# A change to a kernel

A Trainium2 kernel in raw Bass. Each change is traced through the code before it is run; then its result is given, and at the end why.

## The inputs

The reference program's inputs, by name, type and shape:

~~~text
x: float32 [50000, 128]
src: int32 [25000]
dst: int32 [25000]
edge_attr_16: float32 [25000, 16]
L0_gnn_W1: float32 [128, 256]
L0_gnn_b1: float32 [256]
L0_gnn_W2: float32 [256, 128]
L0_gnn_b2: float32 [128]
L1_gnn_w1l: float32 [128, 128]
L1_gnn_b1l: float32 [128]
L1_gnn_w1r: float32 [128, 128]
L1_gnn_w2l: float32 [128, 128]
L1_gnn_b2l: float32 [128]
L1_gnn_w2r: float32 [128, 128]
L2_gnn_lin_w: float32 [3, 128, 128]
L2_gnn_edge_w1: float32 [3, 16, 128]
L2_gnn_edge_b1: float32 [3, 128]
L2_gnn_edge_w2: float32 [3, 128, 128]
L2_gnn_edge_b2: float32 [3, 128]
L2_gnn_bias: float32 [3, 128]
L2_gnn_ln_w: float32 [3, 128]
L2_gnn_ln_b: float32 [3, 128]
L3_gnn_W_in: float32 [128, 128]
L3_gnn_a_src_in: float32 [2, 64]
L3_gnn_a_dst_in: float32 [2, 64]
L3_gnn_b_in: float32 [128]
L3_gnn_W_h: float32 [2, 128, 128]
L3_gnn_a_src_h: float32 [2, 2, 64]
L3_gnn_a_dst_h: float32 [2, 2, 64]
L3_gnn_b_h: float32 [2, 128]
L3_gnn_W_out: float32 [128, 128]
L3_gnn_a_src_out: float32 [2, 64]
L3_gnn_a_dst_out: float32 [2, 64]
L3_gnn_b_out: float32 [128]
~~~

## The kernel

This version passes the check below. Parts that the changes do not touch are left out, as marked.

~~~python
import concourse.bass as bass
from concourse import mybir
from contextlib import ExitStack
P = 128
N = 50000
E = 25000
D = 128
ED = 16
T = -(-E // P)
EP = T * P
QUADS = T // 4
QR = 4 * P
HALF = T // 2
NROW = EP + N
GW = D + 2
# ... lines 16 to 20 left out
CARRY_ROW = {1: 0, 2: 32, 3: 64, 4: 96}
FIRSTS = CARRY_ROW[3] + 1
# ... lines 23 to 25 left out
KINDS = ["X", "C1", "C2", "S1", "S2", "LA", "LA", "LB", "GA", "GA", "GA", "GZ"]
class Steps:
    def __init__(self, sem, order, by=1, start=0, stages=KINDS, turns=QUADS):
        self.sem, self.order, self.by, self.start, self.stages, self.turns = sem, order, by, start, stages, turns
    def at(self, stage, turn, step=None):
        names = self.order.get(self.stages[stage], ())
        before = self.turns * sum(len(self.order.get(k, ())) for k in self.stages[:stage])
        k = 0 if step is None else names.index(step) + 1
        return turn * (self.by * len(names)) + (self.start + self.by * (before + k))
    def last(self, stage, turn, step):
        return self.at(stage, turn, step) - self.by * len(self.order[self.stages[stage]])
def gnn_program(nc, a, out):
    f32, i32, bf16 = mybir.dt.float32, mybir.dt.int32, mybir.dt.bfloat16
    ALU, ACT, AX = mybir.AluOpType, mybir.ActivationFunctionType, mybir.AxisListType
    ds = bass.ds
    ctx = ExitStack()
    with ctx:
        def sb(name, shape, dt=f32):
            return ctx.enter_context(nc.sbuf_tensor(name, shape, dt))
# ... lines 45 to 48 left out
        TAB = {s: dram(f"table{s}", (NROW, D)) for s in (1, 2, 3, 4)}
        TAB.update({s: dram(f"table{s}", (EP, D)) for s in (5, 6, 7)})
        TAB.update({s: dram(f"table{s}", (NROW, GW)) for s in (8, 9, 10, 11)})
        XR = {s: dram(f"xrows{s}", (EP, D)) for s in (0, 2, 4, 7)}
# ... lines 53 to 71 left out
        WX = sb("WX", [P, 4, GW + 2])
# ... lines 73 to 76 left out
        rel, deg, wgcn, winv, wl2, dis2, te1, te2, te3, te4 = (
            sb(n, [P, T]) for n in ("rel", "deg", "wgcn", "winv", "wl2", "dis2", "te1", "te2", "te3", "te4"))
        idx_all, idx_l2, idx_dst, idx_x, idx_src = (
            sb(n, [P, T], i32) for n in ("idx_all", "idx_l2", "idx_dst", "idx_x", "idx_src"))
        relL = sb("relL", [1, T])
        cont = sb("cont", [1, T])
# ... lines 83 to 87 left out
        V = sb("V", [HALF, 6, 2, P])
        W4 = sb("W4", [HALF, 4, 2, P])
        HS = sb("HS", [HALF, 4, 2, P])
        ends = sb("ends", [HALF, 2, 12])
        rfa = sb("rfa", [4, T])
        rb = sb("rb", [2, T])
        crow = sb("crow", [4, T + 1])
        brow = sb("brow", [2, T + 1])
        cb = sb("cb", [HALF, 2, 4])
        G = sb("G", [P, T, GW])
# ... lines 98 to 114 stand in the diff
        OT = sb("OT", [P, QR])
        H1T = sb("H1T", [P, 2, QR])
        RO = sb("RO", [P, 4, GW])
        RB = sb("RB", [P, 4, D])
        stat = sb("stat", [P, 4, 6])
        mv = sb("mv", [P, 4, 2])
        sd, rs, nb = (sb(n, [P, 4]) for n in ("sd", "rs", "nb"))
# ... lines 122 to 126 left out
        Gf = G[:, :, :].rearrange("p t c -> p (t c)")
        def lend(at, *shape):
            size = 1
            for n in shape:
                size *= n
            v = Gf[:, at:at + size]
            return v if len(shape) == 1 else v.rearrange("p (x y) -> p x y", x=shape[0])
        ROOM = 6144
        PXT = [lend(b * ROOM, 4, D) for b in (0, 1)]
        PGN = [lend(b * ROOM + 512, 4, D) for b in (0, 1)]
        PTT = [lend(b * ROOM + 1024, QR) for b in (0, 1)]
        PHT = [lend(b * ROOM + 1536, 2, QR) for b in (0, 1)]
        PRO = [[lend(b * ROOM + 2560 + r * 520, 4, GW) for r in range(4)] for b in (0, 1)]
        PYT = [lend(b * ROOM + 4640, 4, D) for b in (0, 1)]
        PST = [lend(b * ROOM + 5152, 4, 6) for b in (0, 1)]
        PMV = [lend(b * ROOM + 5176, 4, 2) for b in (0, 1)]
        PSD = [lend(b * ROOM + 5184, 4) for b in (0, 1)]
        PRS = [lend(b * ROOM + 5188, 4) for b in (0, 1)]
        PNB = [lend(b * ROOM + 5192, 4) for b in (0, 1)]
        av = [lend(2 * ROOM + v * D, D) for v in range(8)]
        avt = lend(2 * ROOM + 8 * D, D)
        FILL = lend(2 * ROOM + 9 * D, 1000)
        raw2 = lend(2 * ROOM + 3000, 2, P + 2)[0:HALF].bitcast(i32)
        srcraw = lend(2 * ROOM + 4000, 2, P)[0:HALF].bitcast(i32)
        x2f = lend(2 * ROOM + 5000, 2, P + 2)[0:HALF]
        w_in, w_rest, w_sum = (lend(2 * ROOM + 6000 + k * 384, 3, D) for k in range(3))
        w_high, w_mid = (lend(2 * ROOM + 7200 + k * 192, 3, 64).bitcast(bf16) for k in (0, 1))
        b_in, b_rest, b_sum = (lend(2 * ROOM + 7600 + k * 384, 3, D)[0:3] for k in range(3))
        b_high, b_mid = (lend(2 * ROOM + 8800 + k * 192, 3, 64)[0:3].bitcast(bf16) for k in (0, 1))
# ... lines 156 to 162 stand in the diff
            return PS[:, b, 0:k * w].rearrange("p (j c) -> p j c", j=k)
        def sums_of(kind, h, j, w, rows=P):
            if kind in ONE_BANK:
                return PS[0:rows, 2 * h, j * D:j * D + D]
            return PS[0:rows, 2 * h + j % 2, (j // 2) * GW:(j // 2) * GW + w]
        def first_sums(kind, w):
            return PS[0:FIRSTS, 1 if kind in ONE_BANK else 5, 0:w]
        def all_sums(h, lo=0, hi=D):
            return PS[:, 2 * h:2 * h + 2, 0:2 * GW].rearrange("p b (k c) -> p k b c", k=2)[:, :, :, lo:hi]
        def by_bank(v):
            return v.rearrange("p (k b) c -> p k b c", b=2)
        def pair(b, w=GW):
# ... lines 175 to 191 left out
        e_split = Steps(sem("e_split"), {"E": ("high", "rest1", "mid", "rest2", "placed")}, 1, 0, ["E"], QUADS)
# ... lines 193 to 200 left out
        def psteps(name, order, by=1):
            return [Steps(sem(f"{name}{b}"), {"P": order}, by, 0, ["P"], PLAIN_TURNS) for b in (0, 1)]
        q_ld = psteps("q_ld", ("x",), 16)
        q_v = psteps("q_v", ("stats1", "aggr1", "rs1", "nb1", "h1b", "xb", "x1", "stats2", "aggr2", "rs2", "nb2",
                             "xc", "y", "yx", "stats3", "aggr3", "rs3", "nb3", "xo", "r8", "r9", "r10", "r11", "xf"))
        q_p = psteps("q_p", ("gT1", "h1a", "h1b", "t1", "gT2", "h2", "rA", "rB", "gT3", "h8", "r8", "h9", "r9",
                             "h10", "r10", "r11"))
        q_a = psteps("q_a", ("sd1", "half1", "g1", "gT1", "h1a", "t1", "sd2", "half2", "g2", "gT2", "h2", "rA", "sd3", "half3", "g3", "gT3",
                             "h8", "h9", "h10"))
        q_st = {t: psteps(f"q_st{t}_", (t,), 16) for t in ("t1", "t2", "t3", "t4", "t8", "t9", "t10", "t11", "out")}
        AGG = ("C1", "C2", "S1", "S2", "LA", "LB", "GA", "GZ")
# ... lines 212 to 220 stand in the diff
        carry = steps("carry", {k: four if k in CHAINED else ("firsts", "t0") for k in AGG})
        mprod = steps("mprod", {"LA": four, "LB": four, "GA": ("quad",), "GZ": ("quad",)}, 1, 4)
        own = steps("own", {k: ("rows",) for k in ("C1", "C2", "S1", "S2", "GA", "GZ")}, 16)
        xin = steps("xin", {k: ("rows",) for k in ("C2", "S2", "LB", "GZ")}, 16)
        eas = steps("eas", {k: ("attr",) for k in ("LA", "LB")}, 16)
        st_t = steps("st_t", {k: ("table",) for k in KINDS if k != "GZ"}, 16)
        st_x = steps("st_x", {k: ("rows",) for k in ("X", "C2", "S1", "S2", "LB")}, 16)
        st_o = [steps(f"st_o{j}", {"GZ": ("rows",)}, 16) for j in range(4)]
        vd = steps("vd", {
            "X": ("stats", "aggr", "rs", "nb"),
            "C1": ("own", "comb", "h1b"),
            "C2": ("own", "bias", "comb", "x", "stats", "aggr", "rs", "nb"),
            "S1": ("comb", "rB"),
            "S2": ("comb", "x", "stats", "aggr", "rs", "nb"),
            "LA": ("comb", "stats", "aggr", "rs", "nb"),
            "LB": ("comb", "stats", "aggr", "rs", "nb", "lnw", "lnb", "x", "stats2", "aggr2", "rs2", "nb2"),
            "GA": ("den", "comb", "dene", "rden", "norm"),
            "GZ": ("den", "comb", "dene", "rden", "norm", "bias", "x")})
        pd = steps("pd", {
            "C1": ("uT", "h1a", "h1b", "rows"), "S1": ("oT", "uT", "hT", "rA", "rB"), "S2": ("gT", "rows"),
            "LA": ("nT", "rows"), "LB": ("gT", "rows"), "GA": ("uT", "rows")}, 1, 4)
        ad = steps("ad", {
            "X": ("sd", "g"), "C1": ("uT", "h1a", "rows"), "C2": ("sd", "g"),
            "S1": ("oT", "uT", "hT", "rA"), "S2": ("sd", "g"),
            "LA": ("sd", "n"), "LB": ("sd", "n", "sd2", "g"),
            "GA": ("uT", "rows", "nv")})
        ad_t = steps("ad_t", {"S2": ("gT", "rows"), "LB": ("gT", "rows", "nv"), "LA": ("nT", "rows")})
        BEHIND = ("S2", "LB")
        LATE = ("LA", "GA")
        pd_e = steps("pd_e", {k: ("rT", "em") for k in ("LA", "LB")})
        ad_e = steps("ad_e", {k: ("rT",) for k in ("LA", "LB")})
        hself = steps("hself", {"GA": ("own",), "GZ": ("own",)})
# ... lines 253 to 256 left out
        ATTENTION = [s for s, k in enumerate(KINDS) if k in ("GA", "GZ")]
        OWN_SRC = {1: TAB[1], 2: TAB[2], 3: TAB[3], 4: SELF, 8: TAB[8], 9: TAB[9], 10: TAB[10], 11: TAB[11]}
        X_SRC = {2: XR[0], 4: XR[2], 7: XR[4], 11: XR[7]}
        X_DST = {0: XR[0], 2: XR[2], 3: SELF, 4: XR[4], 7: XR[7]}
        STAGES = list(enumerate(KINDS))
        LAST = QUADS - 1
        def quad_rows(t, Q):
            return t[ds(Q * QR, QR), :].rearrange("(j p) c -> p j c", p=P)
        def plain_rows(t, base):
            return t[ds(base, QR), :].rearrange("(p j) c -> p j c", j=4)
        def stage_stored(eng, s):
            for st in (st_t, st_x):
                if KINDS[s] in st.order:
                    eng.wait_ge(st.sem, st.at(s, LAST, st.order[KINDS[s]][-1]))
        def alone(eng, *waits):
            for _, value in waits:
                eng.compute_val(value)
            eng.wait_ge(c_pool, 13)
            for sm, value in waits:
                eng.wait_ge(sm, value)
# ... lines 277 to 307 left out
        def attention_middle(dve, v, link, s):
# ... lines 309 to 313 left out
            for j in range(4):
                dve.wait_ge(gat[j].sem, gat[j].at(s, LAST, "rows"))
            v.tensor_copy(ES[:, :, :], G[:, :, D:GW].rearrange("p t h -> p h t")).then_inc(m_v.sem, 1)
# ... lines 317 to 360 left out
            v.tensor_copy(PT[:, 2:4, :].rearrange("p k t -> p (k t)"), PS[:, 5, 0:2 * T]).then_inc(m_v.sem, 1)
        def attention_turns(pe, turn, s):
            mid = ATTENTION.index(s)
            pe.wait_ge(m_v.sem, m_v.at(0, mid, "es"))
            for k in range(6):
                for b in (0, 1):
                    c = 2 * k + b
                    row = (ES[:, k, :] if k < 2 else NV[:, k - 2, :])[:, HALF * b:HALF * b + HALF]
# ... lines 369 to 400 left out
        def _(sp):
# ... lines 402 to 416 left out
            def load_x(m, b):
                if not isinstance(m, int) or m:
                    alone(sp, (q_v[b].sem, q_v[b].last(0, m, "xo")))
                sp.dma_start(PXT[b], plain_rows(x, base(m, b))).then_inc(q_ld[b].sem, 16)
            def keep(m, b, name, ready, rows, to=None):
# ... lines 422 to 424 left out
                tab, shift = (out, 0) if name == "out" else (TAB[int(name[1:])], EP)
# ... lines 426 to 436 left out
            def load_attributes(m):
# ... lines 438 to 440 left out
                else:
                    sp.dma_start(ea_in[:, :, :],
                                 ea[ds(m * QR, QR), :].rearrange("(p j) c -> p j c", j=4)).then_inc(e_ld, 16)
            def plain(m):
# ... lines 445 to 449 left out
                keep_norm(m, 1, 1)
                keep_rows(m, 0, 1)
                if at < LAST:
                    alone(sp, (e_split.sem, e_split.at(0, m, "rest1")))
                    load_attributes(m + 1)
                keep_norm(m, 0, 2)
# ... lines 456 to 462 stand in the diff
                sp.dma_start(quad_rows(TAB[1], m), GN[:, :, :]).then_inc(st_t.sem, 16)
                alone(sp, (e_cp, m + 1))
                sp.dma_start(EAT[:, ds(m * QR, QR)], eat[:, :]).then_inc(e_st, 16)
                keep_rows(m, 1, 2)
                keep_attention(m, 0, (lambda: load_x(m + 1, 0)) if at < PLAIN_TURNS - 1 else None)
            load_attributes(0)
# ... lines 469 to 471 left out
            with sp.Fori(1, PLAIN_TURNS - 2) as m:
# ... lines 473 to 476 left out
            sp.wait_ge(e_st, 16 * QUADS)
            for s, kind in STAGES[1:]:
# ... lines 479 to 481 left out
                def load_attr(n):
                    alone(sp, (pd_e.sem, pd_e.at(s, n) if isinstance(n, int) and n == 0 else pd_e.last(s, n, "rT")))
                    sp.dma_start(eat[:, :], EAT[:, ds(quad(n) * QR, QR)]).then_inc(eas.sem, 16)
                def load(n):
                    first = isinstance(n, int) and n == 0
                    if kind in own.order:
                        used, step = {"S1": (pd, "oT")}.get(kind, (vd, "comb"))
                        sp.wait_ge(used.sem, used.at(s, n) if first else used.last(s, n, step))
                        w = GW if kind in hself.order else D
                        sp.dma_start(OWN[:, :, 0:w], quad_rows(OWN_SRC[s], quad(n))).then_inc(own.sem, 16)
                    if kind in xin.order:
                        sp.wait_ge(vd.sem, vd.at(s, n) if first else vd.last(s, n, "x"))
                        sp.dma_start(XIN[:, :, :], quad_rows(X_SRC[s], quad(n))).then_inc(xin.sem, 16)
                def store_x(n):
                    xstep = {"C2": "x", "S2": "x", "LB": "x"}.get(kind)
                    if xstep:
                        sp.wait_ge(vd.sem, vd.at(s, n, xstep))
                        sp.dma_start(quad_rows(X_DST[s], quad(n)), RB[:, :, :]).then_inc(st_x.sem, 16)
                def store(n):
                    astep, rows = {"C2": ("g", GN[:, :, :]), "C1": ("rows", RO[:, :, 0:D]),
                                   "S1": ("rA", RO[:, :, 0:D]), "S2": ("rows", RO[:, :, 0:D]),
                                   "LA": ("rows", RO[:, :, 0:D]), "LB": ("rows", RO[:, :, :]),
                                   "GA": ("rows", RO[:, :, :])}[kind]
                    done = ad_t if kind in ad_t.order else ad
                    sp.wait_ge(done.sem, done.at(s, n, astep))
                    sp.dma_start(quad_rows(TAB[s + 1], quad(n)), rows).then_inc(st_t.sem, 16)
                    if kind == "S1":
                        sp.wait_ge(vd.sem, vd.at(s, n, "rB"))
                        sp.dma_start(quad_rows(X_DST[s], quad(n)), RB[:, :, :]).then_inc(st_x.sem, 16)
                if kind == "GZ":
                    load(0)
                    with sp.Fori(0, LAST) as n:
                        load(n + 1)
                else:
                    behind = kind in BEHIND + LATE
                    def turn(n):
                        at = n if isinstance(n, int) else 1
                        if kind in eas.order and at < LAST - 2:
# ... lines 520 to 527 left out
                    if kind in eas.order:
# ... lines 529 to 532 left out
                    with sp.Fori(1, LAST - 2) as n:
# ... lines 534 to 537 left out
        def _(pool):
# ... lines 539 to 554 left out
                   allow_small_or_imprecise_dtypes=True).then_inc(c_pool, 1)
            g.iota(te1[:, :], [[P, T]], base=0, channel_multiplier=1,
                   allow_small_or_imprecise_dtypes=True).then_inc(c_pool, 1)
            g.memset(ea_last[:, :, :], 0.0).then_inc(c_pool, 1)
            fill2 = FILL[0:100, :].rearrange("p (a c) -> p a c", c=2)
            g.memset(fill2[:, :, 0:1], -1.0).then_inc(c_pool, 1)
            g.memset(fill2[:, :, 1:2], 0.0).then_inc(c_pool, 1)
# ... lines 562 to 569 stand in the diff
            pool.wait_ge(p_fill, 16)
            def node_scatter(n):
                for j in range(4):
                    if not isinstance(n, int) or n:
                        pool.wait_ge(n_sc[j], n * 16)
                g.tensor_copy(idx_slot[:, 0:4], idx_dst[:, ds(n * 4, 4)]).then_inc(n_idx, 1)
                g.tensor_copy(node_slot[:, :, :], node_val[:, ds(n * 4, 4), :]).then_inc(n_val, 1)
                alone(pool, (n_idx, n + 1), (n_val, n + 1))
                for j in range(4):
                    g.indirect_dma_start(NODE, bass.IndirectOffsetOnAxis(ap=idx_slot[:, j:j + 1], axis=0),
                                         node_slot[:, j, :], None, bounds_check=N - 1,
                                         oob_is_err=False).then_inc(n_sc[j], 16)
            def node_gather(n):
                g.tensor_copy(idx_slot[:, 0:4], idx_src[:, ds(n * 4, 4)]).then_inc(n_idx, 1)
                alone(pool, (n_idx, n + (QUADS + 1)))
                for j in range(4):
                    g.indirect_dma_start(node_slot[:, j, :], None, NODE,
                                         bass.IndirectOffsetOnAxis(ap=idx_slot[:, j:j + 1], axis=0)).then_inc(n_g[j], 16)
                for j in range(4):
                    pool.wait_ge(n_g[j], n * 16 + 16)
                g.tensor_copy(node_src[:, ds(n * 4, 4), :], node_slot[:, :, :]).then_inc(n_cp, 1)
                pool.wait_ge(n_cp, n + 1)
            def beside_plain(m):
                for j in range(4):
                    if not isinstance(m, int) or m:
                        pool.wait_ge(gat[j].sem, gat[j].at(0, m))
                g.tensor_copy(idx_slot[:, 4:8], idx_x[:, ds(m * 4, 4)]).then_inc(idxed.sem, 1)
                if isinstance(m, int) and m == 0:
                    pool.wait_ge(idxed.sem, 1)
# ... lines 599 to 605 stand in the diff
                rest = [e_rest[:, k, :].rearrange("p (j c) -> p j c", j=4) for k in (0, 1)]
                if not isinstance(m, int) or m:
                    pool.wait_ge(e_tr, m)
                def cutting(ins, name):
                    ins.then_inc(e_split.sem, 1)
                    alone(pool, (e_split.sem, e_split.at(0, m, name)))
                alone(pool, (e_ld, m * 16 + 16))
# ... lines 613 to 620 left out
            HALF_TURNS = QUADS // 2
# ... lines 622 to 624 left out
            with pool.Fori(1, HALF_TURNS) as m:
# ... lines 626 to 629 left out
            node_scatter(QUADS - 1)
            for j in range(4):
                pool.wait_ge(n_sc[j], 16 * QUADS)
            with pool.Fori(0, HALF_TURNS - 1) as m:
                beside_plain(m + (HALF_TURNS + 1))
                node_gather(m * 2)
                node_gather(m * 2 + 1)
# ... lines 637 to 673 stand in the diff
                    for h in (0, 1):
                        gh = G[:, ds(Q4, 4), 64 * h:64 * h + 64]
                        g.tensor_tensor(gh, gh, wide(PT[:, h, ds(Q4, 4)], 64), ALU.mult)
                    g.tensor_copy(G[:, ds(Q4, 4), D:GW],
                                  PT[:, 0:2, ds(Q4, 4)].rearrange("p h j -> p j h")).then_inc(mprod.sem, 1)
                def own_rows(n):
                    Q4 = n * (-4) + 4 * LAST
                    pool.wait_ge(own.sem, own.at(s, n, "rows"))
                    for h in (0, 1):
                        oh = OWN[:, :, 64 * h:64 * h + 64]
                        last = g.tensor_tensor(oh, oh, wide(PT[:, 2 + h, ds(Q4, 4)], 64), ALU.mult)
                    last.then_inc(hself.sem, 1)
                def scatter(n):
                    Q4 = n * (-4) + 4 * LAST
                    for j in range(4):
                        pool.wait_ge(st_o[j].sem, st_o[j].at(s, n))
                    g.tensor_copy(idx_slot[:, 0:4], idx_dst[:, ds(Q4, 4)]).then_inc(m_idx, 1)
                    alone(pool, (m_idx, n + 1), (vd.sem, vd.at(s, n, "x")))
                    for j in range(4):
                        g.indirect_dma_start(out, bass.IndirectOffsetOnAxis(ap=idx_slot[:, j:j + 1], axis=0),
# ... lines 694 to 700 left out
                if kind == "GZ":
                    scatter(0)
                with pool.Fori(2, LAST) as n:
                    messages(n + 1)
                    own_rows(n)
                    if kind == "GZ":
                        scatter(n - 1)
                own_rows(LAST)
                if kind == "GZ":
                    scatter(LAST - 1)
                    scatter(LAST)
            for j in range(4):
                pool.wait_ge(st_o[j].sem, 16 * QUADS)
        @block.vector
        def _(dve):
# ... lines 716 to 727 left out
            FI, A, last, cm0, lm1, lm0, lm = FI4[:, 0], A4[:, 0], V[:, 0], V[:, 1], V[:, 2], V[:, 3], V[:, 4]
# ... lines 729 to 822 left out
            for j in (3, 2, 1, 0):
                for i in range(j + 1, 5):
                    row = CARRY_ROW[i]
# ... lines 826 to 833 left out
            def norm_sums(q, m, b, x_, k):
                for j in range(4):
                    i = v.bn_stats(PST[b][:, j, :], x_[:, j, :])
                i.then_inc(q.sem, 1)
                alone(dve, (q.sem, q.at(0, m, f"stats{k}")))
# ... lines 839 to 841 left out
            def norm_coef(q, m, b, k):
                dve.wait_ge(q_a[b].sem, q_a[b].at(0, m, f"sd{k}"))
                v.reciprocal(PRS[b], PSD[b]).then_inc(q.sem, 1)
                dve.wait_ge(q.sem, q.at(0, m, f"rs{k}"))
# ... lines 846 to 852 left out
            def sums2(m, b):
                dve.wait_ge(q_p[b].sem, q_p[b].at(0, m, "t1"))
                step_b(m, b, v.tensor_tensor(PXT[b], PXT[b], bank(4 * b + 3), ALU.add), "x1")
                norm_sums(q_v[b], m, b, PXT[b], 2)
            def sums3(m, b):
# ... lines 858 to 860 left out
                step_b(m, b, v.tensor_tensor(PYT[b], bank(4 * b + 3), on4(b2l_r[:, :]), ALU.add), "y")
# ... lines 862 to 876 left out
            def attention(m, b, *tables):
                for t in tables:
# ... lines 879 to 884 left out
                    if t == 11:
                        alone(dve, (q_v[b].sem, q_v[b].at(0, m, "r11")))
                        v.tensor_tensor(PYT[b], PYT[b], PRO[b][1][:, :, 0:D], ALU.add).then_inc(q_v[b].sem, 1)
            def x_step(m, ins, name):
                ins.then_inc(vd.sem, 1)
                alone(dve, (vd.sem, vd.at(0, m, name)))
            def x_sums(m):
# ... lines 892 to 898 stand in the diff
                i.then_inc(vd.sem, 1)
            def x_coef(m):
                dve.wait_ge(ad.sem, ad.at(0, m, "sd"))
                x_step(m, v.reciprocal(rs[:, :], sd[:, :]), "rs")
                v.scalar_tensor_tensor(nb[:, :], mv[:, :, 0], -1.0, rs[:, :], ALU.mult, ALU.mult).then_inc(vd.sem, 1)
            def plain(m):
                at = m if isinstance(m, int) else 1
# ... lines 906 to 935 left out
            with dve.Fori(1, PLAIN_TURNS) as m:
# ... lines 937 to 939 left out
            dve.wait_ge(n_cp, QUADS)
# ... lines 941 to 944 left out
            link(v.tensor_tensor(idx_all[:, :], pos, te3[:, :], ALU.add))
            link(v.scalar_tensor_tensor(te3[:, :], te1[:, :], 1.0, te2[:, :], ALU.add, ALU.mult))
            link(v.tensor_tensor(idx_l2[:, :], pos, te3[:, :], ALU.add))
# ... lines 948 to 954 left out
            link(v.tensor_tensor(wl2[:, :], te4[:, :], te2[:, :], ALU.mult))
# ... lines 956 to 958 left out
            def select(s, n, h, j):
                Q4 = n * (-4) + 4 * LAST
                weight = {"C": wgcn, "S": winv}.get(KINDS[s][0])
                dve.wait_ge(agg.sem, agg.at(s, n, f"t{0 if j == 3 else j}") - 8)
                if j == 3:
                    v.tensor_tensor(LO[:, 4 * h:4 * h + 4, :], iota_row[:, :].unsqueeze(1).to_broadcast([P, 4, P]),
# ... lines 965 to 974 stand in the diff
                    i = v.tensor_scalar(to, iota_row[:, :], rel[:, ds(Q4 + j, 1)], None, ALU.is_equal)
                else:
                    i = v.tensor_scalar(to, iota_row[:, :], rel[:, ds(Q4 + j, 1)], weight[:, ds(Q4 + j, 1)],
                                        ALU.is_equal, ALU.mult)
                i.then_inc(sel.sem, 1)
            def messages(s, n, h):
# ... lines 981 to 988 stand in the diff
                    work()
                alone(dve, (vd.sem, vd.at(s, n, name)))
            def sums(s, n, x_, k="", w1_=(), w2_=()):
                for j in range(4):
                    i = v.bn_stats(stat[:, j, :], x_[:, j, :])
                step(s, n, i, "stats" + k, *w1_)
                for j in range(4):
                    i = v.bn_aggr(mv[:, j, :], stat[:, j, :])
# ... lines 997 to 999 left out
            def coef(s, n, k="", w1_=()):
                dve.wait_ge(ad.sem, ad.at(s, n, "sd" + k))
                step(s, n, v.reciprocal(rs[:, :], sd[:, :]), "rs" + k, *w1_)
                v.scalar_tensor_tensor(nb[:, :], mv[:, :, 0], -1.0, rs[:, :], ALU.mult, ALU.mult).then_inc(vd.sem, 1)
            def aggregated(s, n):
                dve.wait_ge(agg.sem, agg.at(s, n, "t0"))
                dve.wait_ge(carry.sem, carry.at(s, n, "t0"))
            def finish(s, kind, n, h, ahead):
                Q4 = n * (-4) + 4 * LAST
                s3, s2, s1, s0 = ahead
                if kind in ONE_BANK:
                    A, U4, own4 = bank(2 * h), U[:, :, :], OWN[:, :, 0:D]
                else:
                    A, U4, own4 = all_sums(h), by_bank(U[:, :, :]), by_bank(OWN[:, :, 0:D])
                if kind in ("C1", "C2"):
                    dve.wait_ge(own.sem, own.at(s, n, "rows"))
                    ins = v.tensor_tensor(OWN[:, :, 0:D], OWN[:, :, 0:D], wide(dis2[:, ds(Q4, 4)], D), ALU.mult)
                    if kind == "C1":
                        step(s, n, ins, "own")
                        dve.wait_ge(pd.sem, pd.last(s, n, "uT"))
                    else:
                        ins.then_inc(vd.sem, 1)
                        dve.wait_ge(xin.sem, xin.at(s, n, "rows"))
                        step(s, n, v.tensor_tensor(XIN[:, :, :], XIN[:, :, :], on4(b2_r[:, :]), ALU.add), "bias")
                    aggregated(s, n)
                if kind == "C1":
                    v.tensor_tensor(U4, A, own4, ALU.add).then_inc(vd.sem, 1)
# ... lines 1027 to 1030 left out
                elif kind == "C2":
                    step(s, n, v.tensor_tensor(U4, A, own4, ALU.add), "comb", s3)
                    dve.wait_ge(st_x.sem, st_x.at(s, n))
                    dve.wait_ge(ad.sem, ad.last(s, n, "g"))
                    step(s, n, v.tensor_tensor(RB[:, :, :], U[:, :, :], XIN[:, :, :], ALU.add), "x", s2)
                    sums(s, n, RB, "", (s1,), (s0,))
                    coef(s, n)
                elif kind == "S1":
                    dve.wait_ge(pd.sem, pd.last(s, n, "uT"))
                    aggregated(s, n)
                    v.tensor_copy(U4, A).then_inc(vd.sem, 1)
# ... lines 1042 to 1044 left out
                    dve.wait_ge(st_x.sem, st_x.at(s, n))
                    v.tensor_tensor(RB[:, :, :], bank(4), on4(b2l_r[:, :]), ALU.add).then_inc(vd.sem, 1)
                elif kind == "S2":
                    dve.wait_ge(own.sem, own.at(s, n, "rows"))
                    aggregated(s, n)
                    step(s, n, v.tensor_tensor(U4, A, own4, ALU.add), "comb", s3)
                    dve.wait_ge(xin.sem, xin.at(s, n, "rows"))
                    dve.wait_ge(st_x.sem, st_x.at(s, n))
                    dve.wait_ge(ad.sem, ad.last(s, n, "g"))
# ... lines 1054 to 1057 left out
                elif kind in ("LA", "LB"):
                    if kind == "LA":
                        dve.wait_ge(ad.sem, ad.last(s, n, "n"))
# ... lines 1061 to 1064 left out
                else:
# ... lines 1066 to 1068 left out
                    v.tensor_tensor(by_bank(den[:, :, :]), all_sums(h, D, GW), by_bank(ps), ALU.add).then_inc(vd.sem, 1)
                    dve.wait_ge(hself.sem, hself.at(s, n, "own"))
                    if kind == "GA":
                        dve.wait_ge(pd.sem, pd.last(s, n, "uT"))
# ... lines 1073 to 1081 left out
                    else:
                        step(s, n, i, "norm", s0)
                        step(s, n, v.tensor_tensor(U[:, :, :], U[:, :, :], on4(gout_r[:, :]), ALU.add), "bias")
                        dve.wait_ge(xin.sem, xin.at(s, n, "rows"))
                        for j in range(4):
                            dve.wait_ge(st_o[j].sem, st_o[j].at(s, n))
                        v.tensor_tensor(RO[:, :, 0:D], U[:, :, :], XIN[:, :, :], ALU.add).then_inc(vd.sem, 1)
            def finish_lb(s, n):
# ... lines 1090 to 1092 left out
                dve.wait_ge(xin.sem, xin.at(s, n, "rows"))
                dve.wait_ge(st_x.sem, st_x.at(s, n))
                dve.wait_ge(ad.sem, ad.last(s, n, "g"))
# ... lines 1096 to 1124 left out
        def _(pe):
# ... lines 1126 to 1128 left out
            def mm(o, l, r, start=True, stop=True):
                return nc.tensor.matmul(o, l, r, start=start, stop=stop)
# ... lines 1131 to 1158 left out
            def turned(m, b, k):
                if k == 1 and not (isinstance(m, int) and m == 0):
                    pe.wait_ge(q_v[b].sem, q_v[b].at(0, m))
                for j in range(4):
                    if j % 2 == 0:
                        pe.wait_ge(q_a[b].sem, q_a[b].at(0, m, (f"half{k}", f"g{k}")[j // 2]))
# ... lines 1165 to 1167 left out
            def convolutions(m, b):
                turned(m, b, 1)
                mm(PS[:, 4 * b + 1], w1[:, 0:P], PTT[b]).then_inc(q_p[b].sem, 1)
                mm(PS[:, 4 * b + 2], w1[:, P:2 * P], PTT[b]).then_inc(q_p[b].sem, 1)
                pe.wait_ge(q_a[b].sem, q_a[b].at(0, m, "h1a"))
                pe.wait_ge(q_v[b].sem, q_v[b].at(0, m, "h1b"))
                for j in range(4):
                    for k in (0, 1):
                        i = mm(bank(4 * b + 3)[:, j, :], PHT[b][:, k, P * j:P * j + P], w2[:, k, :], k == 0, k == 1)
                i.then_inc(q_p[b].sem, 1)
            def sage(m, b):
                turned(m, b, 2)
                mm(PS[:, 4 * b + 1], w1r[:, :], PTT[b]).then_inc(q_p[b].sem, 1)
                pe.wait_ge(q_a[b].sem, q_a[b].at(0, m, "h2"))
                rows4(bank(4 * b + 2), PHT[b][:, 0, :], w2l[:, :]).then_inc(q_p[b].sem, 1)
                rows4(bank(4 * b + 3), PHT[b][:, 0, :], w2r[:, :]).then_inc(q_p[b].sem, 1)
            def attention(m, b):
                turned(m, b, 3)
                for l, hT, at in ((0, PTT[b], None), (1, PHT[b][:, 0, :], "h8"), (2, PHT[b][:, 1, :], "h9"),
# ... lines 1187 to 1189 left out
                    if l < 3:
                        mm(PS[:, 4 * b + 1], WX[:, l, 0:D], hT).then_inc(q_p[b].sem, 1)
                    if l:
                        pe.wait_ge(q_v[b].sem, q_v[b].at(0, m, f"r{7 + l}"))
                    rows4(pair(4 * b + 2), hT, WX[:, l, 0:GW]).then_inc(q_p[b].sem, 1)
            def plain(m):
# ... lines 1196 to 1199 left out
                alone(pe, (e_split.sem, e_split.at(0, m, "placed")))
# ... lines 1201 to 1206 left out
            with pe.Fori(1, PLAIN_TURNS) as m:
# ... lines 1208 to 1211 left out
            def edge_hidden(s, n):
                pe.wait_ge(eas.sem, eas.at(s, n, "attr"))
                mm(PS[:, 4, :], ew1[:, s - 5, :], eat[:, :]).then_inc(pd_e.sem, 1)
            def edge_terms(s, n):
                l = s - 5
                pe.wait_ge(ad_e.sem, ad_e.at(s, n, "rT"))
                pe.wait_ge(mprod.sem, mprod.at(s, n))
                mm(PS[:, 5, :], ones_row[:, :], eb2[:, l, :, :].rearrange("p j c -> p (j c)"), True, False)
                for j in range(4):
                    i = mm(bank(5)[:, j, :], H1T[:, 0, P * j:P * j + P], ew2[:, l, :], False, j == 3)
                i.then_inc(pd_e.sem, 1)
            def tile(s, n, h, j, between=None):
                kind = KINDS[s]
                w = GW if kind in hself.order else D
                if j == 3:
                    if kind in hself.order:
# ... lines 1228 to 1252 stand in the diff
                    row = CARRY_ROW[j + 1]
                    low, high = row, row + 1
                    pe.wait_ge(carry.sem, carry.at(s, n) + (3 - j))
                elif j == 3:
                    low, high = CARRY_ROW[4], CARRY_ROW[4] + 1
                    pe.wait_ge(carry.sem, carry.at(s, n))
                else:
                    low, high = 0, CARRY_ROW[4] + 1
                    pe.wait_ge(carry.sem, carry.at(s, n, "firsts"))
                mm(A, LO[low:high, slot, :], CR[low:high, h, 0:w], False, True).then_inc(agg.sem, 1)
            def finish(s, kind, n, ahead):
                t3, t2, t1, t0 = ahead
                if kind == "C1":
# ... lines 1266 to 1270 left out
                    mm(PS[:, 5, :], w1[:, 0:P], UT[:, :]).then_inc(pd.sem, 1)
                    mm(PS[:, 6, :], w1[:, P:2 * P], UT[:, :]).then_inc(pd.sem, 1)
# ... lines 1273 to 1275 left out
                    for j in range(4):
                        for k in (0, 1):
                            i = mm(bank(7)[:, j, :], H1T[:, k, P * j:P * j + P], w2[:, k, :], k == 0, k == 1)
# ... lines 1279 to 1281 left out
                elif kind == "C2":
                    for t in ahead:
                        t()
                elif kind == "S1":
                    pe.wait_ge(own.sem, own.at(s, n, "rows"))
# ... lines 1287 to 1292 left out
                    mm(PS[:, 6, :], w1l[:, :], UT[:, :], True, False)
                    mm(PS[:, 6, :], w1r[:, :], OT[:, :], False, True).then_inc(pd.sem, 1)
                    t1()
                    pe.wait_ge(ad.sem, ad.at(s, n, "hT"))
                    rows4(bank(7), H1T[:, 0, :], w2l[:, :]).then_inc(pd.sem, 1)
                    t0()
                    rows4(bank(4), H1T[:, 0, :], w2r[:, :]).then_inc(pd.sem, 1)
                elif kind == "LA":
# ... lines 1301 to 1303 left out
                    turn4(PS[:, 6], GN).then_inc(pd.sem, 1)
                elif kind == "GA":
# ... lines 1306 to 1320 left out
            def tail_turn(s, n):
# ... lines 1322 to 1324 left out
                turn4(PS[:, 6 if KINDS[s] == "LB" else 4], GN).then_inc(pd.sem, 1)
            def tail_rows(s, n):
                pe.wait_ge(ad_t.sem, ad_t.at(s, n, "gT"))
                if KINDS[s] == "S2":
                    rows4(bank(7), OT[:, :], linw[:, 0, :]).then_inc(pd.sem, 1)
                else:
                    rows4(pair(6, GW + 2), OT[:, :], WX[:, 0, :]).then_inc(pd.sem, 1)
# ... lines 1332 to 1383 left out
        def _(act):
            def f(o, i, fn, **kw):
                return nc.scalar.activation(o, i, fn, **kw)
# ... lines 1387 to 1389 left out
            f(sd[:, 0:1], te4[:, 0:1], ACT.Sqrt, bias=eps[:, :]).then_inc(p_a, 1)
            act.wait_ge(c_load, LOADED)
            def norm(m, b, k, before):
                act.wait_ge(q_v[b].sem, q_v[b].at(0, m, f"aggr{k}"))
                f(PSD[b], PMV[b][:, :, 1], ACT.Sqrt, bias=eps[:, :]).then_inc(q_a[b].sem, 1)
            def apply(m, b, k, st):
                act.wait_ge(q_v[b].sem, q_v[b].at(0, m, f"nb{k}"))
                act.wait_ge(*st)
                for j in range(4):
                    i = f(PGN[b][:, j, :], PXT[b][:, j, :], ACT.Relu, scale=PRS[b][:, j:j + 1], bias=PNB[b][:, j:j + 1])
                    if j % 2:
                        i.then_inc(q_a[b].sem, 1)
            def applied(m, b, k):
                st = q_st["t1" if k == 2 else "t3"][b]
                apply(m, b, k, (st.sem, st.at(0, m, st.order["P"][0]) if k > 1 else st.at(0, m)))
# ... lines 1405 to 1407 left out
            def hidden(m, b, name, to, bias):
                act.wait_ge(q_p[b].sem, q_p[b].at(0, m, name))
                f(PHT[b][:, to, :], PS[:, 4 * b + 1, :], ACT.Relu, bias=bias).then_inc(q_a[b].sem, 1)
            def convolved(m, b):
# ... lines 1412 to 1414 left out
                f(PRO[b][0][:, :, 0:D], bank(4 * b + 3), ACT.Copy).then_inc(q_a[b].sem, 1)
            def sampled(m, b):
# ... lines 1417 to 1420 left out
                f(PRO[b][1][:, :, 0:D], bank(4 * b + 2), ACT.Copy).then_inc(q_a[b].sem, 1)
# ... lines 1422 to 1424 left out
            def plain(m):
# ... lines 1426 to 1440 left out
                f(sd[:, :], mv[:, :, 1], ACT.Sqrt, bias=eps[:, :]).then_inc(ad.sem, 1)
# ... lines 1442 to 1444 left out
                hidden(m, 1, "h1a", 0, b1[:, 0:1])
                applied(m, 0, 2)
                turned(m, 0, 2)
                convolved(m, 1)
                norm(m, 1, 2, None)
                hidden(m, 0, "h2", 0, b1l[:, 0:1])
                applied(m, 1, 2)
# ... lines 1452 to 1458 stand in the diff
                f(eat[:, :].rearrange("c (p j) -> c j p", j=4), PS[:, 5, :].rearrange("c (j p) -> c j p", j=4),
                  ACT.Copy).then_inc(e_cp, 1)
                sampled(m, 0)
                turned(m, 1, 2)
                norm(m, 0, 3, None)
                hidden(m, 1, "h2", 0, b1l[:, 0:1])
                applied(m, 0, 3)
# ... lines 1466 to 1473 left out
            with act.Fori(1, PLAIN_TURNS) as m:
# ... lines 1475 to 1480 left out
            def sqrts(s, n, k=""):
                act.wait_ge(vd.sem, vd.at(s, n, "aggr" + k))
                f(sd[:, :], mv[:, :, 1], ACT.Sqrt, bias=eps[:, :]).then_inc(ad.sem, 1)
            def scaled(s, n, fn, k="", from_=RB, to=GN):
                act.wait_ge(vd.sem, vd.at(s, n, "nb" + k))
                for j in range(4):
                    i = f(to[:, j, :], from_[:, j, :], fn, scale=rs[:, j:j + 1], bias=nb[:, j:j + 1])
                i.then_inc(ad.sem, 1)
            def edge_relu(s, n):
                act.wait_ge(pd_e.sem, pd_e.at(s, n, "rT"))
                f(H1T[:, 0, :], PS[:, 4, :], ACT.Relu, bias=eb1[:, s - 5:s - 4]).then_inc(ad_e.sem, 1)
            def carried(s, n, h, *tiles):
                w = GW if KINDS[s] in hself.order else D
                kind = KINDS[s]
                for j in tiles:
                    if kind not in CHAINED and j == 3:
                        act.wait_ge(rsum.sem, rsum.at(s, n, "rows"))
                        f(CR[0:FIRSTS, h, 0:w], first_sums(kind, w), ACT.Copy).then_inc(carry.sem, 1)
                    if kind in CHAINED or j == 0:
                        row, to = (CARRY_ROW[j], h) if j else (CARRY_ROW[4], 1 - h)
                        act.wait_ge(agg.sem, agg.at(s, n, f"t{j}"))
                        f(CR[row:row + 1, to, 0:w], sums_of(kind, h, j, w, 1), ACT.Copy).then_inc(carry.sem, 1)
            def finish(s, kind, n, ahead):
                late = not isinstance(n, int) or n > 0
                def out_rows():
                    act.wait_ge(st_t.sem, st_t.at(s, n))
                    act.wait_ge(pd.sem, pd.at(s, n, "rA" if kind == "S1" else "rows"))
                    f(RO[:, :, 0:D], bank(7), ACT.Copy).then_inc(ad.sem, 1)
                if kind == "C2":
# ... lines 1510 to 1514 left out
                elif kind == "C1":
# ... lines 1516 to 1520 left out
                    f(H1T[:, 0, :], PS[:, 5, :], ACT.Relu, bias=b1[:, 0:1]).then_inc(ad.sem, 1)
                    ahead(1, 0)
                    out_rows()
                elif kind == "S1":
# ... lines 1525 to 1531 left out
                    f(H1T[:, 0, :], PS[:, 6, :], ACT.Relu, bias=b1l[:, 0:1]).then_inc(ad.sem, 1)
# ... lines 1533 to 1539 left out
                elif kind == "LA":
# ... lines 1541 to 1549 left out
                    f(OT[:, :], PS[:, 6, :], ACT.Relu, scale=lnw_c[:, l:l + 1],
                      bias=lnb_c[:, l:l + 1]).then_inc(ad_t.sem, 1)
# ... lines 1552 to 1558 left out
                elif kind == "GA":
# ... lines 1560 to 1563 left out
                    f(OT[:, :], PS[:, 4, :], ACT.Relu, bias=gb_c[:, s - 8:s - 7]).then_inc(ad.sem, 1)
                else:
                    ahead(3, 2, 1, 0)
            def attention_rows(s, n, done):
                Q4 = n * (-4) + 4 * LAST
                act.wait_ge(st_t.sem, st_t.at(s, n))
                act.wait_ge(pd.sem, pd.at(s, n, "rows"))
# ... lines 1571 to 1573 left out
            def tail_turned(s, n):
                act.wait_ge(pd.sem, pd.at(s, n, "gT"))
                f(OT[:, :], PS[:, 6 if KINDS[s] == "LB" else 4, :], ACT.Copy).then_inc(ad_t.sem, 1)
            def tail_out(s, n):
                if KINDS[s] in ("S2", "LA"):
                    act.wait_ge(st_t.sem, st_t.at(s, n))
                    act.wait_ge(pd.sem, pd.at(s, n, "rows"))
                    f(RO[:, :, 0:D], bank(7), ACT.Copy).then_inc(ad_t.sem, 1)
# ... lines 1582 to 1642 left out
~~~

## The check

Each version is built for the chip and then run in the instruction-level simulator with its race detector on. The run must end, and the outputs must be finite and agree with the reference within bounds. A version can fail by a data race, a semaphore race, a deadlock, NaN or inf, wrong values, a read of memory that it has not written, or a refusal by the build. The simulator fills memory that was never written with NaN and refuses most reads of bytes that still belong to an earlier tile.

## Change 1, to the kernel above

~~~diff
--- before.py
+++ after.py
@@ -98,17 +98,17 @@
         NV = sb("NV", [P, 4, T])
         ES = sb("ES", [P, 2, T])
         PT = sb("PT", [P, 4, T])
-        M = sb("M", [P, 4, GW])
         idx_slot = sb("idx_slot", [P, 8], i32)
         node_slot = sb("node_slot", [P, 4, 2])
         S = sb("S", [P, 8, P])
         LO = sb("LO", [P, 8, P])
         CR = sb("CR", [P, 2, GW])
-        FS = sb("FS", [P, 2, 3, 160])
+        FS = sb("FS", [P, 2, 3 * FIRSTS + 96])
         relK = sb("relK", [P, T])
         keep = sb("keep", [1, T])
         OWN = sb("OWN", [P, 4, GW])
         XIN = sb("XIN", [P, 4, D])
+        M = XIN
         U = sb("U", [P, 4, D])
         GN = sb("GN", [P, 4, D])
         UT = sb("UT", [P, QR])
@@ -156,7 +156,6 @@
         is_part = lend(2 * ROOM + 9200, 3)
         E8 = lend(2 * ROOM + 9300, 4, 8 * ED)
         node_val, node_src = (lend(2 * ROOM + 10000 + k * 2 * T, T, 2) for k in (0, 1))
-        MP = lend(2 * ROOM + 11000, 8, D)
         e_rest = lend(2 * ROOM + 9300 + 512, 2, 4 * ED)
         PS = ctx.enter_context(nc.psum_tensor("PS", [P, 8, 512], f32))
         def bank(b, w=D, k=4):
@@ -212,9 +211,8 @@
         four = ("t3", "t2", "t1", "t0")
         def steps(name, order, by=1, start=0):
             return Steps(sem(name), order, by, start)
-        idxed = steps("idxed", {k: ("slots",) for k in KINDS if k not in ("GA", "GZ")})
+        idxed = steps("idxed", {"X": ("slots",)})
         gat = [steps(f"gat{j}", {k: ("rows",) for k in KINDS}, 16) for j in range(4)]
-        m_free = steps("m_free", {k: four for k in ("C1", "C2", "S1", "S2")}, 1, 4)
         sel = steps("sel", {k: four for k in AGG})
         rsum = steps("rsum", {k: ("rows",) for k in AGG if k not in CHAINED})
         agg = steps("agg", {k: four for k in AGG}, 1, 8)
@@ -456,7 +454,7 @@
                 keep_rows(m, 1, 1)
                 for j in range(4):
                     sp.wait_ge(gat[j].sem, gat[j].at(0, m, "rows"))
-                sp.dma_start(quad_rows(XR[0], m), M[:, :, 0:D]).then_inc(st_x.sem, 16)
+                sp.dma_start(quad_rows(XR[0], m), M[:, :, :]).then_inc(st_x.sem, 16)
                 keep_norm(m, 1, 2)
                 keep_rows(m, 0, 2)
                 sp.wait_ge(ad.sem, ad.at(0, m, "g"))
@@ -562,8 +560,7 @@
             g.memset(crow[:, :], 0.0).then_inc(c_pool, 1)
             g.memset(brow[:, :], -BIG).then_inc(c_pool, 1)
             g.memset(CR[:, :, :], 0.0)
-            g.memset(FS[:, :, :, :], 0.0).then_inc(m_free.sem, 4)
-            g.memset(M[:, :, :], 0.0).then_inc(agg.sem, 8)
+            g.memset(FS[:, :, :], 0.0).then_inc(agg.sem, 8)
             g.memset(den[:, :, :], 0.0).then_inc(mprod.sem, 4)
             g.memset(GN[:, :, :], 0.0).then_inc(pd.sem, 4)
             pool.wait_ge(p_ready, 1)
@@ -599,7 +596,7 @@
                 else:
                     alone(pool, (idxed.sem, idxed.at(0, m, "slots")), (st_x.sem, st_x.at(0, m)), (ad.sem, ad.at(0, m)))
                 for j in range(4):
-                    g.indirect_dma_start(M[:, j, 0:D], None, x,
+                    g.indirect_dma_start(M[:, j, :], None, x,
                                          bass.IndirectOffsetOnAxis(ap=idx_slot[:, 4 + j:5 + j], axis=0)
                                          ).then_inc(gat[j].sem, 16)
                 from_ = ea_last if isinstance(m, int) and m == LAST else ea_in
@@ -637,37 +634,19 @@
             beside_plain(LAST)
             for n in (LAST - 2, LAST - 1, LAST):
                 node_gather(n)
-            def gather_quad(s, table, idx, w, n, half):
-                Q4 = n * (-4) + 4 * LAST
-                for j in range(4):
-                    pool.wait_ge(gat[j].sem, gat[j].at(s, n) - 16)
-                at = 4 * half
-                g.tensor_copy(idx_slot[:, at:at + 4], idx[:, ds(Q4, 4)]).then_inc(idxed.sem, 1)
-                for j in (3, 2, 1, 0):
-                    free = mprod if KINDS[s] in ("LA", "LB") else m_free
-                    used = (free.sem, free.last(s, n, f"t{j}"))
-                    alone(pool, used, *([(idxed.sem, idxed.at(s, n, "slots"))] if j == 3 else []))
-                    g.indirect_dma_start(M[:, j, 0:w], None, table,
-                                         bass.IndirectOffsetOnAxis(ap=idx_slot[:, at + j:at + j + 1], axis=0)
-                                         ).then_inc(gat[j].sem, 16)
-            def gathers(s, table, idx, w):
-                with pool.Fori(0, QUADS // 2) as m:
-                    gather_quad(s, table, idx, w, m * 2, 0)
-                    gather_quad(s, table, idx, w, m * 2 + 1, 1)
-                gather_quad(s, table, idx, w, LAST, 0)
             pool.wait_ge(p_ready, 2)
             for t in q_st.values():
                 for b in (0, 1):
                     pool.wait_ge(t[b].sem, 16 * PLAIN_TURNS)
             for s, kind in STAGES[1:]:
                 stage_stored(pool, s - 1)
+                idx, w = idx_l2 if kind in ("LA", "LB") else idx_all, GW if kind in hself.order else D
+                for t in reversed(range(T)):
+                    g.indirect_dma_start(G[:, t, 0:w], None, TAB[s],
+                                         bass.IndirectOffsetOnAxis(ap=idx[:, t:t + 1], axis=0)
+                                         ).then_inc(gat[t % 4].sem, 16)
                 if kind not in hself.order:
-                    gathers(s, TAB[s], idx_l2 if kind in ("LA", "LB") else idx_all, D)
                     continue
-                for t in reversed(range(T)):
-                    g.indirect_dma_start(G[:, t, :], None, TAB[s],
-                                         bass.IndirectOffsetOnAxis(ap=idx_all[:, t:t + 1], axis=0)
-                                         ).then_inc(gat[t % 4].sem, 16)
                 pool.wait_ge(m_v.sem, m_v.at(0, ATTENTION.index(s), "weights"))
                 def messages(n):
                     Q4 = n * (-4) + 4 * LAST
@@ -892,7 +871,7 @@
                 for j in range(4):
                     dve.wait_ge(gat[j].sem, gat[j].at(0, m, "rows"))
                 for j in range(4):
-                    i = v.bn_stats(stat[:, j, :], M[:, j, 0:D])
+                    i = v.bn_stats(stat[:, j, :], M[:, j, :])
                 x_step(m, i, "stats")
                 for j in range(4):
                     i = v.bn_aggr(mv[:, j, :], stat[:, j, :])
@@ -965,10 +944,11 @@
                                     wide(relK[:, ds(Q4, 4)], P), ALU.is_equal)
                     if KINDS[s] not in CHAINED:
                         rel3 = rel[:, ds(Q4 + 1, 3)]
+                        firsts = FS[:, h, :].rearrange("p (i c) -> p i c", c=FIRSTS + 32)[:, :, 0]
                         if weight is None:
-                            v.tensor_scalar(FS[:, h, :, 0], rel3, 0.0, None, ALU.is_equal)
+                            v.tensor_scalar(firsts, rel3, 0.0, None, ALU.is_equal)
                         else:
-                            v.scalar_tensor_tensor(FS[:, h, :, 0], rel3, 0.0, weight[:, ds(Q4 + 1, 3)],
+                            v.scalar_tensor_tensor(firsts, rel3, 0.0, weight[:, ds(Q4 + 1, 3)],
                                                    ALU.is_equal, ALU.mult)
                 to = S[:, 4 * h + j, :]
                 if weight is None:
@@ -981,8 +961,10 @@
                 dve.wait_ge(pd_e.sem, pd_e.at(s, n, "em"))
                 for j in (3, 2, 1, 0):
                     dve.wait_ge(gat[j].sem, gat[j].at(s, n, "rows"))
-                    v.scalar_tensor_tensor(MP[:, 4 * h + j, :], M[:, j, 0:D], wl2[:, ds(n * (-4) + (4 * LAST + j), 1)],
-                                           bank(5)[:, j, :], ALU.mult, ALU.add).then_inc(mprod.sem, 1)
+                    t = n * (-4) + (4 * LAST + j)
+                    row = G[:, ds(t, 1), 0:D]
+                    v.scalar_tensor_tensor(row, row, wl2[:, ds(t, 1)], bank(5)[:, j:j + 1, :],
+                                           ALU.mult, ALU.add).then_inc(mprod.sem, 1)
             def step(s, n, ins, name, *meanwhile):
                 ins.then_inc(vd.sem, 1)
                 for work in meanwhile:
@@ -1228,25 +1210,20 @@
                         pe.wait_ge(mprod.sem, mprod.at(s, n, "quad"))
                     pe.wait_ge(vd.sem, vd.at(s, n, "comb") - 2 * len(vd.order[kind]))
                 def rows_of(i):
-                    if kind in hself.order:
-                        return G[:, ds(n * (-4) + (4 * LAST + i), 1), :].rearrange("p t c -> p (t c)")
                     if kind in ("LA", "LB"):
                         pe.wait_ge(mprod.sem, mprod.at(s, n, f"t{i}"))
-                        return MP[:, 4 * h + i, :]
-                    pe.wait_ge(gat[i].sem, gat[i].at(s, n, "rows"))
-                    return M[:, i, 0:D]
+                    elif kind not in hself.order:
+                        pe.wait_ge(gat[i].sem, gat[i].at(s, n, "rows"))
+                    return G[:, ds(n * (-4) + (4 * LAST + i), 1), 0:w].rearrange("p t c -> p (t c)")
                 A = sums_of(kind, h, j, w)
                 slot = 4 * h + j
                 pe.wait_ge(sel.sem, sel.at(s, n, f"t{j}"))
                 if j == 3 and kind not in CHAINED:
-                    firsts = FS[:, h, :, :].rearrange("p i c -> p (i c)")
                     for i in (3, 2, 1):
-                        at = P * (i - 1)
-                        r = mm(first_sums(kind, w), firsts[:, at:at + FIRSTS], rows_of(i), i == 3, i == 1)
+                        at = FIRSTS * (i - 1)
+                        r = mm(first_sums(kind, w), FS[:, h, at:at + FIRSTS], rows_of(i), i == 3, i == 1)
                     r.then_inc(rsum.sem, 1)
-                main = mm(A, S[:, slot, :], rows_of(j), True, False)
-                if kind in m_free.order and kind not in hself.order:
-                    main.then_inc(m_free.sem, 1)
+                mm(A, S[:, slot, :], rows_of(j), True, False)
                 if between:
                     between()
                 if kind in CHAINED:
@@ -1452,7 +1429,7 @@
                 act.wait_ge(vd.sem, vd.at(0, m, "nb"))
                 act.wait_ge(st_t.sem, st_t.at(0, m))
                 for j in range(4):
-                    i = f(GN[:, j, :], M[:, j, 0:D], ACT.Relu, scale=rs[:, j:j + 1], bias=nb[:, j:j + 1])
+                    i = f(GN[:, j, :], M[:, j, :], ACT.Relu, scale=rs[:, j:j + 1], bias=nb[:, j:j + 1])
                 i.then_inc(ad.sem, 1)
                 act.wait_ge(e_tr, m + 1)
                 act.wait_ge(e_st, m * 16)
~~~

### Trace

1. The hunks in order.
 - Buffers: `M` stops being its own `[P, 4, GW]` tensor and becomes a name for `XIN` `[P, 4, D]`. `FS` shrinks to `[P, 2, 3 * FIRSTS + 96]`. `MP` goes.
 - Semaphores: `idxed` keeps only stage X. `m_free` goes.
 - SP: the XR[0] store reads `M[:, :, :]`.
 - Pool setup: the memset of `M` goes, and `agg` +8 moves to the `FS` memset.
 - Pool, stage X: the x gather writes `M[:, j, :]`.
 - Pool, stages 1 to 11: `gather_quad` and `gathers` go. Every stage issues 196 gathers into `G[:, t, 0:w]` on `gat[t % 4]`.
 - DVE: `bn_stats` reads the new `M`. The first-row flags use a stride of FIRSTS+32. `messages` works in place in `G` and reads `bank(5)[:, j:j+1, :]`.
 - PE: `rows_of` always reads `G`, the `FS` windows sit at FIRSTS*(i-1), and the `m_free` increment goes.
 - ACT: reads `M[:, j, :]`.

2. Sizes and windows. FIRSTS = 64+1 = 65, so a half of `FS` holds 3*65+96 = 291 = 3*97 elements. The flags land at 0, 97 and 194. The windows are [0,65), [65,130) and [130,195), so i = 1, 2, 3 see their flag at columns 0, 32 and 64. The old form gave 0, 160-128 = 32 and 320-256 = 64. These agree with `CARRY_ROW`, and everything else in each window stays zero from the memset. SBUF use falls.

3. Does anything write `XIN` while stage X still uses it as `M`? The first `xin` load is in C2 and waits `vd.at(2, 0)`, which is past all of C1's vector steps. C1 uses table rows gathered after `stage_stored(pool, 0)`, which waits for the last `st_x` and `st_t`. The store from `M` and ACT's read of `M` are therefore finished. The x gather fills all 128 columns of each row before `bn_stats`, so the lost memset leaves no NaN here.

4. `agg` starts at 8. `select` at stage 1, n=0, j=3 waits `agg.at(1,0,"t0") - 8` = 12-8 = 4. Only the `FS` memset can meet that before PE runs, so the `FS` write follows its own memset, now more directly than before. The remaining direct order of the `CR` memset rests on its place before that memset in Pool's queue, where it stood before.

5. `G` is now written from stage 1, while stage X lends it out as `PXT`, `PTT`, `node_src`, `w_high` and more. What holds the first gather back? Pool waits `p_ready` 2, all nine `q_st` stores for both halves at 16*PLAIN_TURNS, and `stage_stored(pool, 0)`. SP waits `e_cp` m+1 before `keep_rows(m, 1, 2)` and `keep_attention(m, 0, ...)`, so the final `q_st` counts also imply that PE and ACT finished the edge work of that turn. DVE's reads of `node_src` fall around lines 948-954 and the second `p_ready` increment is not printed, so that order cannot be checked here.

6. Between stages, may a gather of stage s overwrite rows that stage s-1 still reads? The last table store of s-1 needs the last turn's comb, which needs every tile matmul of that stage. `stage_stored(pool, s - 1)` waits for that store. In LA and LB the DVE rewrite of a row comes before PE's read through `mprod`. No overwrite is found.

7. Operands. `row` is `[P, 1, 128]` and the PSUM operand is `[P, 1, 128]`, the only tensor input from PSUM. The scalar is `[P, 1]`. In and out cover the same elements, so no shifted overlap arises. `rows_of` gives `[P, w]`. LA reads w=D columns, which the gather wrote. These are legal.

8. The gather semaphores. T = ceil(25000/128) = 196 and QUADS = 49. The new loop is
 `for t in reversed(range(T)): g.indirect_dma_start(G[:, t, 0:w], ...).then_inc(gat[t % 4].sem, 16)`
 with no wait inside. In stage 1, t=195 increments `gat[3]`, as do t=191, 187, down to 3. That is 49 DMAs on one semaphore, with no wait of the kernel between them.

9. Who waits on them? PE in C1 runs `pe.wait_ge(gat[i].sem, gat[i].at(s, n, "rows"))` and then reads `G[:, 192 - 4n + i]`. Stage X leaves each semaphore at 16*49 = 784. For stage 1, n=0, i=3 the wait is for 800, meant for t=195. For n=1 it is 816 (t=191), for n=24 it is 1184 (t=99), and for n=48 it is 1568 (t=3). Only the last is a full count. While the value climbs from 784 to 800, increments from t=191 or t=187 count as well as those from t=195.

10. Is there an order that makes the increments of t=195 come first? The Trainium skill's page "DMA: Bandwidth & Descriptors" says a DMA counts up as up to 16 engines finish independently, nothing orders DMAs across engines, and two DMAs in flight on one semaphore can meet the earlier one's wait before its data has landed. Pool's program order covers only the issue. Thus 800 can be reached with some engines of t=195 missing, and PE would read part of `G[:, 195]` from stage X scratch.

11. Did the old code rely on the same thing? Its `gat[j].at(s, n) - 16` alone would leave two DMAs in flight. It also waited `free.last(s, n, f"t{j}")`. For C and S kinds that is PE's main matmul of turn n-1, which itself waited `gat[j]` for n-1. For LA and LB it is DVE's `mprod`, which waited likewise. Each `gat[j]` therefore had one DMA in flight, and the removal of `m_free` and this wait takes that away. GA and GZ issued all 196 at once before, but `attention_middle` waits `gat[j].at(s, LAST, "rows")`, the full count, which no subset can meet. The partial waits in C1, C2, S1, S2 and in `messages` for LA and LB are new in this respect.

12. A deadlock is not seen: totals per stage remain 49*16 per semaphore, and removed waits have no remaining waiter. `idxed` in stage X keeps its numbering because X comes first.

13. Weighing. Layout, aliasing, stage order and operand shapes hold where printed. The fault is the intermediate `gat` wait, met first in C1 at turn 0, where increments of several unordered gathers can meet one threshold. It exists on every schedule as a missing order. The stale read of `G` is its possible consequence, so the semaphore race ranks first and a data race on `G` second. The forecast is that the race detector refuses the version on `gat` in stage 1.

Verdict before the run: it fails with a semaphore race (chance of passing: 9 in 100).

### Result

The version failed with a semaphore race.

~~~text
SemaphoreRace: PE (I-13882) waits for semaphore $157 gat3 >= 800, which can be met by Pool (I-1848) (incremented it to 800) and also by Pool (I-1884) (incremented it to 848): on hardware the wait may pass after either.
~~~

## Trying a fix

Steps 8 to 11 found this. PE's wait for `gat3` at 800 is meant for t=195. The increment to 848 is t=191's, issued with no wait between. A repair must order each gather after its predecessor on that semaphore; one Pool wait covers PE and `messages` alike and keeps turn-by-turn use of `G`.

~~~diff
--- before.py
+++ after.py
@@ -643,4 +643,5 @@
                 idx, w = idx_l2 if kind in ("LA", "LB") else idx_all, GW if kind in hself.order else D
                 for t in reversed(range(T)):
+                    pool.wait_ge(gat[t % 4].sem, gat[t % 4].at(s, (T - 1 - t) // 4))
                     g.indirect_dma_start(G[:, t, 0:w], None, TAB[s],
                                          bass.IndirectOffsetOnAxis(ap=idx[:, t:t + 1], axis=0)
~~~

For t=195 the new wait is 784, the end of stage X; for t=191 it is 800, so the increment to 848 follows the one PE counted. The same holds for every later turn and stage, and Pool waits only for its own DMAs, so no cycle arises. The remaining risk is a fault hidden so far: the early writes of `G` against DVE's reads of `node_src`, whose order rests on left-out lines. That risk is the smaller one. Chance of passing: 80 in 100.

The patched version passed the check.

The run confirms that ordering the gathers on each semaphore removes the refusal; the patched version was not run on a chip. The patch cures the fault but over-orders GA and GZ: `attention_middle` already takes the full count, yet their gathers are now held to one in flight on each of the four semaphores. The sentence that a repair must order each gather after its predecessor is too strict: an increment ordered after the wait that does not count it is safe as well. In the cause, "The increment to 848 is t=191's" is false: by the count, t=191 raises it to 816 and t=183 to 848. The forecast's "increment to 848" likewise belongs to t=183.

## Why change 1 failed

The Trainium skill's page "DMA: Bandwidth & Descriptors" gives the rule: a DMA's engines finish independently, so with several DMAs in flight on one semaphore a count short of the full total does not tell which of them has landed. It reports stale partitions on trn2 from two DMAs in flight on one semaphore, so a chip could be harmed too. Before the change, `free.last(s, n, f"t{j}")` waited for a consumer that had waited for the previous gather.

The trace in hindsight. The verdict was right. Steps 8 to 10 decided it, and the values 784, 800, 816, 1184 and 1568 recount correctly. Step 11 names what protected the old code and why GA and GZ are safe.

Step 10 is false in "part of `G[:, 195]` from stage X scratch": that row starts at flat element 195*130 = 25350, while the highest `lend` printed for the changed version, that of `node_src`, ends at 12288+10000+784 = 23072.

Step 5 left the order of `p_ready` and `node_src` open and guessed where the reads stand. The run of the patched version reports no fault there. It does not test the data race on `G` that step 13 ranked second, because the patch restores the order whose lack would cause that race.

To carry over. When a change removes the free-slot waits between DMAs that share a semaphore, check whether those waits also kept one DMA in flight, and whether any consumer waits for less than the full count.
